# A change to a kernel

A Trainium2 kernel in raw Bass. Each change is traced through the code before it is run; then its result is given, and at the end why.

## The inputs

From the reference program:

~~~python
kernel_name = 'mk_cond_resid_d4_seqx_r2_4bebe5'
~~~

The reference program's inputs, by name, type and shape:

~~~text
x: float32 [32, 128, 2048]
cond_128: float32 [32, 128]
fside_S_0: float32 [128]
L0_cond_W0: float32 [128, 128]
L0_cond_b0: float32 [128]
L0_cond_W1: float32 [128, 128]
L0_cond_b1: float32 [128]
L0_cond_W2: float32 [128, 8]
L0_cond_b2: float32 [8]
L0_cond_weight: float32 [8, 128, 128, 1]
L0_cond_bias_k: float32 [8, 128]
L1_cond_weight: float32 [128, 32, 9]
L1_cond_c_weight: float32 [128, 128]
L2_cond_W0: float32 [128, 128]
L2_cond_b0: float32 [128]
L2_cond_W1: float32 [128, 128]
L2_cond_b1: float32 [128]
L2_cond_W2: float32 [128, 8]
L2_cond_b2: float32 [8]
L2_cond_weight: float32 [8, 128, 128, 1]
L2_cond_bias_k: float32 [8, 128]
L3_cond_W0: float32 [128, 128]
L3_cond_b0: float32 [128]
L3_cond_W1: float32 [128, 128]
L3_cond_b1: float32 [128]
L3_cond_W2: float32 [128, 8]
L3_cond_b2: float32 [8]
L3_cond_weight: float32 [8, 128, 128, 1]
L3_cond_bias_k: float32 [8, 128]
~~~

## The kernel

This version passes the check below. Parts that the changes do not touch are left out, as marked.

~~~python
import itertools
from contextlib import ExitStack
import concourse.bass as bass
from concourse import mybir
F32 = mybir.dt.float32
F32R = mybir.dt.float32r
ALU = mybir.AluOpType
ACT = mybir.ActivationFunctionType
AX_X = mybir.AxisListType.X
P = 128
B = 32
L = 2048
K = 8
PH = 4
G = 4
CG = P // G
T = L // PH
TAPS = 9
SHIFTS = 3
TAPMATS = SHIFTS * PH
NL = 3
OG = 16
NOG = P // OG
HO = OG // 2
HALF_ROWS = P // 2
# ... lines 26 to 38 stand in the diff
LAST_WAIT = 5
# ... lines 40 to 46 stand in the diff
    return slice(CG * g, CG * (g + 1))
# ... lines 48 to 54 stand in the diff
        def sem(name):
            return ctx.enter_context(nc.semaphore(name))
        def two(name, shape, dt=F32):
            return [sb(f"{name}{j}", shape, dt) for j in range(2)]
        x_sb = two("x_sb", [P, G, T])
        x_hi = two("x_hi", [P, PER, T], F32R)
        x_lo = two("x_lo", [P, PER, T], F32R)
        x1_hi = two("x1_hi", [P, PH, T + 2], F32R)
        x1_lo = two("x1_lo", [P, PH, T + 2], F32R)
        x2_hi = two("x2_hi", [P, G, T], F32R)
        x2_lo = two("x2_lo", [P, G, T], F32R)
        y_all = sb("y_all", [P, YBUFS, PER, T])
        a0_hi = two("a0_hi", [P, G, P], F32R)
# ... lines 68 to 75 stand in the diff
        conv_lo = sb("conv_lo", [P, TAPMATS, P], F32R)
        c0_all = sb("c0_all", [P, B])
        d_all = sb("d_all", [P, B, G])
        e_all = sb("e_all", [P, B])
        consts_sb = sb("consts_sb", [P, P + OG + HO + G + CG])
# ... lines 81 to 89 stand in the diff
        hid0 = sb("hid0", [P, NL, B])
        hid1 = sb("hid1", [P, NL, B])
        lmax = sb("lmax", [B, NL])
        lsub = sb("lsub", [B, NL, K])
# ... lines 94 to 100 stand in the diff
        c2_att = sb("c2_att", [P, NOG, B])
        def by_og(flat, at):
            return flat[:, at:at + NOG * P].rearrange("p (g m) -> p g m", g=NOG)
        m_flat = m_all[:].rearrange("p n m -> p (n m)")
        mix_f = [by_og(m_flat, NOG * P * n) for n in range(NL)]
# ... lines 106 to 112 stand in the diff
        mix_parts = [[by_og(x2_flat[half][n // 2], NOG * P * (n % 2)) for half in range(2)] for n in range(NL)]
        def by_batch(flat, at):
            return flat[:, at:at + B * HO].rearrange("p (b o) -> p b o", b=B)
        spread = [[by_batch(b[:].rearrange("p j m -> p (j m)"), 0) for b in (conv_hi, conv_lo)]]
        spread += [[by_batch(x2_flat[half][1], NOG * P + B * HO * n) for half in range(2)] for n in range(NL - 1)]
        a23_all = [y_all[:].rearrange("p s q t -> p (s q t)").rearrange("p (n m) -> p n m", n=B), m_all]
        cond_sb = net_sb[:, N_COND:N_COND + B]
# ... lines 120 to 125 stand in the diff
        cv_ps = banks("cv_ps", G)
        aux_ps = banks("aux_ps", G)
        net_loaded = sem("net_loaded")
        net2_loaded = sem("net2_loaded")
        consts_loaded = sem("consts_loaded")
        mix_loaded = [sem(f"mix_loaded{n}") for n in range(NL)]
        bias_loaded = sem("bias_loaded")
        conv_loaded = sem("conv_loaded")
        e_loaded = sem("e_loaded")
        x_loaded = [sem(f"x_loaded{j}") for j in range(2)]
        x_first = [sem(f"x_first{j}") for j in range(2)]
# ... lines 137 to 142 stand in the diff
        h_made = [sem(f"h{n}_made") for n in range(2)]
        gelus = [sem(f"gelus{n}") for n in range(2)]
# ... lines 145 to 152 stand in the diff
        att_t_made = sem("att_t_made")
        att_t_ready = sem("att_t_ready")
        spread_hi = [sem(f"spread_hi{n}") for n in range(NL)]
# ... lines 156 to 162 stand in the diff
        bias_out = sem("bias_out")
        c2_att_ready = sem("c2_att_ready")
        e_made = sem("e_made")
        e_out = sem("e_out")
        m_made = sem("m_made")
        m_out = sem("m_out")
        zero_cols = sem("zero_cols")
        conv_split = sem("conv_split")
        a0_split = sem("a0_split")
        m_split = sem("m_split")
        x_hi_done = sem("x_hi_done")
# ... lines 174 to 178 left out
        x2_hi_done = sem("x2_hi_done")
        x2_lo_done = sem("x2_lo_done")
        y_done = sem("y_done")
        y_out = sem("y_out")
        last_out = sem("last_out")
        prep_ps = [cv_ps[:, 2, :], cv_ps[:, 3, :], cv_ps[:, 0, :], cv_ps[:, 1, :]]
        RING = len(prep_ps)
        def mix_bank(n, half):
            return prep_ps[(2 * n + half) % RING]
        def mix_columns(n, half):
            layer, j = n // ROUNDS, ROUND * OG * (n % ROUNDS)
# ... lines 190 to 197 stand in the diff
        att_ps = [aux_ps[:, 0, 0:B], aux_ps[:, 1, 0:B], aux_ps[:, 1, B:2 * B]]
        block = ctx.enter_context(nc.Block())
        @block.sync
        def _(sp):
            def load_half(n, h):
                sp.dma_start(x_sb[n % 2][:, PER * h:PER * (h + 1)],
                             x[n, :, PER * h:PER * (h + 1), :]).then_inc(x_first[h], DMA)
# ... lines 205 to 224 stand in the diff
                    sp.wait_ge(y_out, PH * (B - 1) + p // 2 + 1)
                else:
                    sp.wait_ge(last_out, p // 2 + 1)
                sp.dma_start(out[B - 1, :, p, :], y_all[:, k % YBUFS, p % PER]).then_inc(stored[k % YBUFS], DMA)
            def store(n, h):
                k = HALVES * n + h
                sp.wait_ge(y_out, PH * n + PER * (h + 1))
# ... lines 232 to 259 stand in the diff
                replicate_m(n // 2 + 1, part)
                if n + 4 < B:
                    load(n + 4)
                if 0 <= n - 1 < B - 1:
                    store(n - 1, 0)
                    store(n - 1, 1)
            for p in range(PH):
                store_last(p)
            for j in range(YBUFS):
                parts = HALVES * B // YBUFS + (j in [(HALVES * (B - 1) + h) % YBUFS for h in range(HALVES)])
# ... lines 270 to 299 stand in the diff
                    pe.matmul(prep_ps[RING - 1][:, 0:P], w0_sb[:, 0, :], w0_sb[:, 1, :], start=True, stop=True)
            def bias_d():
                pe.wait_ge(bias_loaded, 2 * DMA)
                for g in range(G):
# ... lines 304 to 324 stand in the diff
                    pe.wait_ge(mix_out_v, MIXES)
                    pe.wait_ge(mix_out_a, MIXES)
                wait(pe, m_out, m + 1 - RING)
                for k in range(QUAD):
                    n = QUAD * m + k
                    mm = pe.matmul(prep_ps[m % RING][:, P * k:P * (k + 1)], a23_all[0][:, n, :], a23_all[1][:, n, :],
                                   start=True, stop=True)
                mm.then_inc(m_made, 1)
            def bias_e():
                pe.wait_ge(c2_att_ready, 1)
                pe.wait_ge(bias_out, 2)
                for n in range(1, NL):
                    pe.matmul(e_ps, bias_sb[:, n, :], att_t[:, n, :], start=(n == 1), stop=False)
                for g in range(NOG):
                    mm = pe.matmul(e_ps, w3_sb[:, g, :], c2_att[:, g, :], start=False, stop=(g == NOG - 1))
                mm.then_inc(e_made, 1)
            def layer0_steps(n, p):
                if n == 0 and p == 0:
                    pe.wait_ge(att_split, 4)
# ... lines 344 to 347 left out
                i, steps = 0, 3 * G
                for g in range(G):
# ... lines 350 to 352 left out
                    for w, a in ((a0_hi, x_hi), (a0_lo, x_hi), (a0_hi, x_lo)):
                        mm = pe.matmul(aux_ps[:, p, :], w[n % 2][rows(p), g, :], a[h][rows(p), g % PER, :],
                                       start=(i == 0), stop=(i == steps - 1))
                        i += 1
                        if i == steps:
                            mm.then_inc(l0_done, 1)
                        yield
            def conv_steps(n, g):
                if n == 0 and g == 0:
                    pe.wait_ge(conv_split, 2)
                    pe.wait_ge(zero_cols, 4)
                    pe.wait_ge(m_out, B // QUAD)
# ... lines 365 to 367 left out
                for j in range(TAPMATS):
                    s, q = j // PH, j % PH
                    for w, a in ((conv_hi, x1_hi), (conv_lo, x1_hi), (conv_hi, x1_lo)):
                        mm = pe.matmul(cv_ps[:, g, :], w[rows(g), j, :], a[n % 2][rows(g), q, s:s + T],
                                       start=(i == 0), stop=(i == steps - 1))
                        i += 1
                        if i == steps:
                            mm.then_inc(conv_done, 1)
                        yield
            def out_bank(n, p):
                return (cv_ps if n == B - 1 else aux_ps)[:, p, :]
            def out_steps(n, p):
# ... lines 380 to 385 left out
                i, steps = 0, 3 * G
                for g in range(G):
                    for w, a in ((m_hi, x2_hi), (m_lo, x2_hi), (m_hi, x2_lo)):
                        mm = pe.matmul(out_bank(n, p), w[n % 2][rows(p), g, :], a[n % 2][rows(p), g, :],
                                       start=(i == 0), stop=(i == steps - 1))
                        i += 1
                        if i == steps:
                            mm.then_inc(y_done, 1)
                        yield
            def lane(g):
                for _ in range(LAG * g):
                    yield
                for n in range(B - 1):
                    yield from layer0_steps(n + 1, g)
                    conv = conv_steps(n, g)
                    if 0 < n < B - 2:
                        yield from itertools.islice(conv, CONV_A)
                        yield from out_steps(n - 1, g)
                    yield from conv
                yield from out_steps(B - 3, g)
                yield from conv_steps(B - 1, g)
                yield from out_steps(B - 2, g)
                for _ in range(LAST_WAIT - LAG * g):
                    yield
                yield from out_steps(B - 1, g)
# ... lines 411 to 489 stand in the diff
                    act.wait_ge(l0_done, PH * n + p + 1)
                    nc.scalar.activation(x1_hi[n % 2][:, p, 1:T + 1], aux_ps[:, p, :], ACT.Identity,
                                         bias=c0_all[:, n:n + 1]).then_inc(x1_hi_done, 1)
            def x2_out(n):
                for g in range(G):
                    act.wait_ge(conv_done, PH * n + g + 1)
                    nc.scalar.activation(x2_hi[n % 2][:, g, :], cv_ps[:, g, :], ACT.Identity,
                                         bias=d_all[:, n, g:g + 1]).then_inc(x2_hi_done, 1)
            def evacuate_y(n, phases=range(PH)):
                for p in phases:
                    k = HALVES * n + p // PER
                    if p % PER == 0:
                        wait(act, stored[k % YBUFS], DMA * (k // YBUFS))
                    act.wait_ge(y_done, PH * n + p + 1)
# ... lines 504 to 524 stand in the diff
                    x2_out(n - 1)
                if n + 1 < B:
                    x1_out(n + 1)
                if 0 < n < B - 2:
                    evacuate_y(n - 1)
            evacuate_y(B - 3)
            x2_out(B - 1)
            evacuate_y(B - 2)
            evacuate_y(B - 1, range(0, PH, 2))
        @block.gpsimd
        def _(pool):
            nc.gpsimd.memset(ones_sb[:], 1.0).then_inc(ones_set, 1)
            for j in range(2):
                for buf in (x1_hi[j], x1_lo[j]):
                    nc.gpsimd.memset(buf[:, :, 0:T + 2:T + 1].bitcast(F32), 0.0).then_inc(zero_cols, 1)
            def add_identity(n):
# ... lines 541 to 561 stand in the diff
                nc.gpsimd.tensor_tensor(a0_lo[n % 2][:], src, a0_hi[n % 2][:].bitcast(F32),
# ... lines 563 to 570 stand in the diff
                nc.gpsimd.tensor_tensor(m_lo[n % 2][:], src, m_hi[n % 2][:].bitcast(F32),
# ... lines 572 to 586 stand in the diff
                centre = conv_f[:, PH + q, rows(q)]
                nc.gpsimd.tensor_tensor(centre, centre, eye32_sb, ALU.add).then_inc(pool_chain, 1)
            pool.wait_ge(pool_chain, PH)
            pool.wait_ge(mix_made, ROUNDS)
            nc.gpsimd.tensor_copy(conv_hi[:], conv_f[:]).then_inc(conv_split, 1)
            pool.wait_ge(conv_split, 1)
            nc.gpsimd.tensor_tensor(conv_lo[:], conv_f[:], conv_hi[:].bitcast(F32), ALU.subtract).then_inc(conv_split, 1)
            split_a0(0)
            split_a0(1)
            for n in range(B):
                if n + 2 < B:
# ... lines 598 to 600 left out
        def _(dve):
            steps = [0]
            def after(ins):
                steps[0] += 1
                ins.then_inc(chain, 1)
                dve.wait_ge(chain, steps[0])
            def mix_evacuate(n):
                dve.wait_ge(mix_made, n + 1)
                nc.vector.tensor_copy(mix_columns(n, 0),
                                      mix_bank(n, 0).rearrange("p (g b o) -> p g b o", g=ROUND,
                                                               b=B)).then_inc(mix_out_v, 1)
            def split_x_lo(n, h):
                dve.wait_ge(x_hi_done, HALVES * n + h + 1)
                nc.vector.tensor_tensor(x_lo[h][:], x_sb[n % 2][:, PER * h:PER * (h + 1)], x_hi[h][:].bitcast(F32),
                                        ALU.subtract).then_inc(x_lo_done, 1)
            def split_x(n, h):
                dve.wait_ge(x_loaded[n % 2], DMA * ((n + 1) // 2 if n % 2 else n // 2))
                wait(dve, l0_done, PH * n)
                nc.vector.tensor_copy(x_hi[h][:], x_sb[n % 2][:, PER * h:PER * (h + 1)]).then_inc(x_hi_done, 1)
                split_x_lo(n, h)
            def x1_out(n):
                for p in range(PH):
                    dve.wait_ge(x1_hi_done, PH * n + p + 1)
                    nc.vector.scalar_tensor_tensor(x1_lo[n % 2][:, p, 1:T + 1], aux_ps[:, p, :], c0_all[:, n:n + 1],
                                                   x1_hi[n % 2][:, p, 1:T + 1].bitcast(F32), ALU.add,
                                                   ALU.subtract).then_inc(x1_lo_done, 1)
            def x2_out(n):
                for g in range(G):
                    dve.wait_ge(x2_hi_done, PH * n + g + 1)
# ... lines 630 to 681 stand in the diff
                                    fside_sb.unsqueeze(2).to_broadcast([P, G, B]), ALU.add).then_inc(bias_out, 1)
# ... lines 683 to 697 stand in the diff
            split_x(1, 1)
            for n in range(B + 1):
                if 0 < n:
                    x2_out(n - 1)
                if n + 1 < B:
                    x1_out(n + 1)
                if n + 2 < B:
                    split_x(n + 2, 0)
                    split_x(n + 2, 1)
            for p in range(1, PH, 2):
                k = HALVES * (B - 1) + p // PER
                dve.wait_ge(stored[k % YBUFS], DMA * (k // YBUFS))
# ... lines 710 to 716 stand in the diff
    from concourse.bass_utils import run_bass_kernel_spmd
    a = {n: np.asarray(v) for n, v in inputs.items()}
    layers = ("L0", "L2", "L3")
    def stack(name, axis):
        return np.stack([a[f"{n}_cond_{name}"] for n in layers], axis=axis)
    taps = a["L1_cond_weight"].reshape(G, CG, CG, TAPS)
    conv = np.zeros((G, CG, SHIFTS, PH, PH, CG), np.float32)
    for s in range(SHIFTS):
        for q in range(PH):
            for p in range(PH):
                k = PH * (s - 1) + q - p + TAPS // 2
                if 0 <= k < TAPS:
                    conv[:, :, s, q, p, :] = taps[:, :, :, k].transpose(0, 2, 1)
    def by_phase(m):
        m = m.reshape(m.shape[0], G, 1, CG)
        return np.broadcast_to(m, (m.shape[0], G, PH, CG)).reshape(m.shape[0], G, P)
    def by_columns(m):
        return m.reshape(K, NOG, 2, HO, P).transpose(2, 0, 3, 1, 4).reshape(P, NOG, P)
    w = [a[f"{n}_cond_weight"][..., 0] for n in layers]
# ... lines 736 to 743 stand in the diff
                                  np.tile(np.eye(CG, dtype=np.float32), (G, 1))], axis=1),
        "mix": np.stack([by_columns(w[0]), by_columns(w[1].transpose(0, 2, 1)), by_columns(w[2])], axis=1),
        "bias": np.concatenate([stack("bias_k", 1).reshape(K, NL * P), np.broadcast_to(
            a["L2_cond_bias_k"].reshape(K, NOG, 2, 1, HO), (K, NOG, 2, K, HO)).reshape(K, NOG * P)], axis=1),
        "w3": by_columns(w[2].transpose(0, 2, 1)),
        "conv": conv.reshape(P, TAPMATS, P),
        "c_weight": by_phase(a["L1_cond_c_weight"].T),
    }
    nc = bacc.Bacc("TRN2", target_bir_lowering=False, num_devices=1)
    arrays, args = {}, []
    for name in _INS:
        v = np.ascontiguousarray(laid[name])
        arrays[f"in_{name}_dram"] = v
        args.append(nc.dram_tensor(f"in_{name}_dram", v.shape, mybir.dt.from_np(v.dtype), kind="ExternalInput").ap())
    args.append(nc.dram_tensor("out_dram", (B, P, PH, T), F32, kind="ExternalOutput").ap())
    cond_resid_kernel(nc, *args)
    got = run_bass_kernel_spmd(nc, [arrays], core_ids=[0]).results[0]["out_dram"]
    return np.ascontiguousarray(got.transpose(0, 1, 3, 2)).reshape(B, P, L)
~~~

## The check

Each version is built for the chip and then run in the instruction-level simulator with its race detector on. The run must end, and the outputs must be finite and agree with the reference within bounds. A version can fail by a data race, a semaphore race, a deadlock, NaN or inf, wrong values, a read of memory that it has not written, or a refusal by the build. The simulator fills memory that was never written with NaN and refuses most reads of bytes that still belong to an earlier tile.

## Change 1, to the kernel above

~~~diff
--- before.py
+++ after.py
@@ -26,13 +26,11 @@
 ROUND = 2
 ROUNDS = NOG // ROUND
 MIXES = NL * ROUNDS
-NETS = (range(0, 1), range(1, NL))
 DMA = 16
 PAIR = 2
 QUAD = 4
 HALVES = 2
 PER = PH // HALVES
-REP_DMAS = G * PH
 YBUFS = 4
 CONV_A = 18
 LAG = 3
@@ -40,7 +38,8 @@
 N_COND, N_W0, N_B0, N_B1 = 0, B, B + NL * P, B + NL * P + NL
 N_W1 = N_B1 + NL
 N_W2 = N_W1 + NL * P
-NET_COLS = N_W2 + NL * K
+N_B2 = N_W2 + NL * K
+NET_COLS = N_B2 + NL * K
 def half_rows(h):
     return slice(HALF_ROWS * h, HALF_ROWS * (h + 1))
 def rows(g):
@@ -48,7 +47,7 @@
 def wait(eng, semaphore, value):
     if value > 0:
         eng.wait_ge(semaphore, value)
-def cond_resid_kernel(nc, x, net, b2, consts, mix, bias, conv, c_weight, w3, out):
+def cond_resid_kernel(nc, x, net, consts, mix, bias, conv, c_weight, w3, out):
     with ExitStack() as ctx:
         def sb(name, shape, dt=F32):
             return ctx.enter_context(nc.sbuf_tensor(name, shape, dt))
@@ -68,8 +67,8 @@
         a0_lo = two("a0_lo", [P, G, P], F32R)
         m_hi = two("m_hi", [P, G, P], F32R)
         m_lo = two("m_lo", [P, G, P], F32R)
-        a0_rep = sb("a0_rep", [P, 2, PAIR, G, P])
-        m_rep = sb("m_rep", [P, 2, PAIR, G, P])
+        a0_rep = sb("a0_rep", [P, 2, G, PAIR, P])
+        m_rep = sb("m_rep", [P, 2, G, PAIR, P])
         a0_all = sb("a0_all", [P, B, P])
         m_all = sb("m_all", [P, B, P])
         conv_hi = sb("conv_hi", [P, TAPMATS, P], F32R)
@@ -81,9 +80,10 @@
         eye_sb, diagonal_sb = consts_sb[:, 0:P], consts_sb[:, P:P + OG]
         mask_sb = consts_sb[:, P + OG:P + OG + HO]
         fside_sb, eye32_sb = consts_sb[:, P + OG + HO:P + OG + HO + G], consts_sb[:, P + OG + HO + G:]
+        a0_dram = nc.dram_tensor("a0_pairs", [B // PAIR, P, PAIR * P], F32).ap()
+        m_dram = nc.dram_tensor("m_pairs", [B // PAIR, P, PAIR * P], F32).ap()
         conv_f = sb("conv_f", [P, TAPMATS, P])
         cw_sb = sb("cw_sb", [P, G, P])
-        b2_sb = sb("b2_sb", [1, NL * K])
         bias_sb = sb("bias_sb", [K, NL, P])
         att3_sb = sb("att3_sb", [P, B])
         ones_sb = sb("ones_sb", [1, B])
@@ -94,7 +94,8 @@
         lexp = sb("lexp", [B, NL, K])
         lsum = sb("lsum", [B, NL])
         linv = sb("linv", [B, NL])
-        att = sb("att", [B, NL, 2, K, HO])
+        exps = sb("exps", [B, NL, 2, K, HO])
+        inverses = sb("inverses", [B, NL, B])
         att_hi = sb("att_hi", [P, NL, B], F32R)
         att_lo = sb("att_lo", [P, NL, B])
         att_t = sb("att_t", [K, NL, B])
@@ -106,7 +107,7 @@
         mix_diagonal = [m_flat[:, NOG * P * n:NOG * P * n + NOG * (P + OG)].rearrange(
             "p (g m) -> p g m", g=NOG)[:, :, 0:OG] for n in range(NL)]
         bias2_rows = by_og(m_flat, NOG * P * NL)[0:K]
-        rep_flat = m_rep[:].rearrange("p s k g m -> p (s k g m)")
+        rep_flat = m_rep[:].rearrange("p s g k m -> p (s g k m)")
         net_sb = rep_flat[:, 0:NET_COLS]
         w3_sb = by_og(rep_flat, NOG * P)
         x2_flat = [[b[:].rearrange("p g t -> p (g t)") for b in pair] for pair in (x2_hi, x2_lo)]
@@ -120,6 +121,7 @@
         w0_sb = net_sb[:, N_W0:N_W0 + NL * P].rearrange("p (n m) -> p n m", n=NL)
         w1_sb = net_sb[:, N_W1:N_W1 + NL * P].rearrange("p (n m) -> p n m", n=NL)
         w2_sb = net_sb[:, N_W2:N_W2 + NL * K].rearrange("p (n k) -> p n k", n=NL)
+        b2_sb = net_sb[0:1, N_B2:N_B2 + NL * K]
         b0_sb, b1_sb = net_sb[:, N_B0:N_B0 + NL], net_sb[:, N_B1:N_B1 + NL]
         def banks(name, n):
             return ctx.enter_context(nc.psum_tensor(name, [P, n, T], F32))
@@ -137,6 +139,8 @@
         a0_rep_loaded = [sem(f"a0_rep_loaded{j}") for j in range(2)]
         m_rep_loaded = [sem(f"m_rep_loaded{j}") for j in range(2)]
         stored = [sem(f"stored{j}") for j in range(YBUFS)]
+        a0_saved = [sem(f"a0_saved{j}") for j in range(2)]
+        m_saved = [sem(f"m_saved{j}") for j in range(2)]
         ones_set = sem("ones_set")
         chain = sem("chain")
         pool_chain = sem("pool_chain")
@@ -145,8 +149,8 @@
         logits_made = sem("logits_made")
         logits_less_max = sem("logits_less_max")
         exp_done = sem("exp_done")
-        att_ready = sem("att_ready")
-        linv_made = sem("linv_made")
+        exps_ready = sem("exps_ready")
+        inverse_made = sem("inverse_made")
         att_made = sem("att_made")
         att_split = sem("att_split")
         att3_ready = sem("att3_ready")
@@ -156,7 +160,7 @@
         spread_lo = [sem(f"spread_lo{n}") for n in range(NL)]
         mix_split = [sem(f"mix_split{n}") for n in range(NL)]
         mix_made = sem("mix_made")
-        mix_eyed = sem("mix_eyed")
+        mix_eyed = [sem(f"mix_eyed{n}") for n in range(NL)]
         mix_out_v = sem("mix_out_v")
         mix_out_a = sem("mix_out_a")
         c_made = sem("c_made")
@@ -190,8 +194,7 @@
             to = a0_all if layer == 0 else a23_all[layer - 1]
             return to[:, :, j:j + ROUND * OG].rearrange("p b (g h o) -> p h g b o", g=ROUND, h=2)[:, half]
         h_ps = [[cv_ps[:, h, 0:B]] + [aux_ps[:, 2 + h, B * n:B * (n + 1)] for n in range(NL - 1)] for h in range(2)]
-        logits_ps = [cv_ps[0:B, 2, 0:K].rearrange("b (n k) -> b n k", k=K),
-                     aux_ps[0:B, 2, 128:128 + (NL - 1) * K].rearrange("b (n k) -> b n k", k=K)]
+        logits_ps = cv_ps[0:B, 2, 0:NL * K].rearrange("b (n k) -> b n k", k=K)
         d_ps = aux_ps[:, 3, 96:96 + G * B].rearrange("p (g n) -> p g n", g=G)
         c2_ps = aux_ps[:, 3, 256:256 + NOG * B].rearrange("p (g n) -> p g n", g=NOG)
         c0_ps, e_ps = aux_ps[:, 2, 256:256 + B], aux_ps[:, 2, 256 + B:256 + 2 * B]
@@ -205,20 +208,24 @@
             def load(n):
                 wait(sp, x_lo_done, HALVES * (n - 1))
                 sp.dma_start(x_sb[n % 2][:], x[n]).then_inc(x_loaded[n % 2], DMA)
-            def replicate(src, dst, loaded, pair, phases):
+            def save(src, scratch, first, last, saved):
+                sp.dma_start(scratch[first:last].rearrange("q p x -> p q x"),
+                             src[:, PAIR * first:PAIR * last, :].rearrange("p (q n) m -> p q (n m)",
+                                                                           n=PAIR)).then_inc(saved, DMA)
+            def replicate(scratch, dst, loaded, pair, phases):
                 for p in phases:
-                    for g in range(G):
-                        sp.dma_start(dst[rows(p), pair % 2, :, g, :],
-                                     src[rows(g), PAIR * pair:PAIR * (pair + 1), :]).then_inc(loaded[pair % 2], DMA)
+                    sp.dma_start(dst[rows(p), pair % 2].rearrange("c g n m -> c g (n m)"),
+                                 scratch[pair].rearrange("(g c) x -> c g x", g=G)).then_inc(loaded[pair % 2], DMA)
             def replicate_a0(pair, phases):
                 if pair < B // PAIR:
+                    sp.wait_ge(a0_saved[min(pair, 1)], DMA)
                     wait(sp, a0_split, 2 * PAIR * (pair - 1))
-                    replicate(a0_all, a0_rep, a0_rep_loaded, pair, phases)
+                    replicate(a0_dram, a0_rep, a0_rep_loaded, pair, phases)
             def replicate_m(pair, phases):
                 if pair < B // PAIR:
-                    sp.wait_ge(m_out, PAIR * pair // QUAD + 1)
+                    sp.wait_ge(m_saved[min(PAIR * pair // QUAD, 1)], DMA)
                     wait(sp, m_split, 2 * PAIR * (pair - 1))
-                    replicate(m_all, m_rep, m_rep_loaded, pair, phases)
+                    replicate(m_dram, m_rep, m_rep_loaded, pair, phases)
             def store_last(p):
                 k = HALVES * (B - 1) + p // PER
                 if p % 2 == 0:
@@ -232,28 +239,32 @@
                 sp.dma_start(out[n, :, PER * h:PER * (h + 1), :], y_all[:, k % YBUFS]).then_inc(stored[k % YBUFS], DMA)
             sp.dma_start(net_sb[:, :N_W1], net[:, :N_W1]).then_inc(net_loaded, DMA)
             sp.dma_start(net_sb[:, N_W1:], net[:, N_W1:]).then_inc(net2_loaded, DMA)
-            sp.dma_start(mix_f[0], mix[:, 0]).then_inc(mix_loaded[0], DMA)
-            sp.dma_start(b2_sb[:], b2).then_inc(net2_loaded, DMA)
             sp.dma_start(consts_sb[:], consts).then_inc(consts_loaded, DMA)
-            sp.dma_start(mix_f[1], mix[:, 1]).then_inc(mix_loaded[1], DMA)
+            for n in range(NL):
+                sp.dma_start(mix_f[n], mix[:, n]).then_inc(mix_loaded[n], DMA)
             sp.dma_start(cw_sb[:], c_weight).then_inc(bias_loaded, DMA)
             sp.dma_start(bias_sb[:], bias[:, :NL * P].rearrange("k (n m) -> k n m", n=NL)).then_inc(bias_loaded, DMA)
-            sp.dma_start(mix_f[2], mix[:, 2]).then_inc(mix_loaded[2], DMA)
             load_half(0, 0)
             load_half(0, 1)
+            sp.dma_start(conv_f[:], conv).then_inc(conv_loaded, DMA)
             sp.dma_start(bias2_rows, bias[:, NL * P:].rearrange("k (g m) -> k g m", g=NOG)).then_inc(e_loaded, DMA)
             sp.dma_start(w3_sb, w3).then_inc(e_loaded, DMA)
-            sp.dma_start(conv_f[:], conv).then_inc(conv_loaded, DMA)
             load(1)
             sp.wait_ge(mix_out_v, ROUNDS)
             sp.wait_ge(mix_out_a, ROUNDS)
+            save(a0_all, a0_dram, 0, 1, a0_saved[0])
             replicate_a0(0, range(PH))
+            save(a0_all, a0_dram, 1, B // PAIR, a0_saved[1])
             replicate_a0(1, range(PH))
             load(2)
+            sp.wait_ge(m_out, 1)
+            save(m_all, m_dram, 0, QUAD // PAIR, m_saved[0])
             sp.wait_ge(e_made, 1)
             sp.wait_ge(bias_out, 2)
             replicate_m(0, range(PH))
             load(3)
+            sp.wait_ge(m_out, B // QUAD)
+            save(m_all, m_dram, QUAD // PAIR, B // PAIR, m_saved[1])
             for n in range(B):
                 part = range(PER * (n % 2), PER * (n % 2 + 1))
                 replicate_a0(n // 2 + 2, part)
@@ -270,30 +281,27 @@
                 sp.wait_ge(stored[j], DMA * parts)
         @block.tensor
         def _(pe):
-            def hidden(layer, nets):
-                pe.wait_ge(net2_loaded if layer else net_loaded, 2 * DMA if layer else DMA)
-                for n in nets:
-                    if layer:
-                        pe.wait_ge(gelus[0], n + 1)
-                    w, a = (w1_sb[:, n, :], hid0[:, n, :]) if layer else (w0_sb[:, n, :], cond_sb)
-                    pe.matmul(h_ps[layer][n], w, a, start=True, stop=True).then_inc(h_made[layer], 1)
-            def logits(part):
-                nets = NETS[part]
-                ps = logits_ps[part]
+            def hidden(layer, n):
+                pe.wait_ge(net2_loaded if layer else net_loaded, DMA)
+                if layer:
+                    pe.wait_ge(gelus[0], n + 1)
+                w, a = (w1_sb[:, n, :], hid0[:, n, :]) if layer else (w0_sb[:, n, :], cond_sb)
+                pe.matmul(h_ps[layer][n], w, a, start=True, stop=True).then_inc(h_made[layer], 1)
+            def logits():
                 pe.wait_ge(ones_set, 1)
-                pe.matmul(ps.rearrange("b n k -> b (n k)"), ones_sb[:], b2_sb[:, K * nets.start:K * nets.stop],
-                          start=True, stop=False, skip_group_check=True)
-                for n in nets:
+                pe.matmul(logits_ps.rearrange("b n k -> b (n k)"), ones_sb[:], b2_sb, start=True, stop=False,
+                          skip_group_check=True)
+                for n in range(NL):
                     pe.wait_ge(gelus[1], n + 1)
-                    mm = pe.matmul(ps[:, n - nets.start, :], hid1[:, n, :], w2_sb[:, n, :], start=False, stop=True,
+                    mm = pe.matmul(logits_ps[:, n, :], hid1[:, n, :], w2_sb[:, n, :], start=False, stop=True,
                                    skip_group_check=True)
                 mm.then_inc(logits_made, 1)
-            def attention(part):
-                pe.wait_ge(consts_loaded, DMA)
-                pe.wait_ge(att_ready, NETS[part].stop)
-                for n in NETS[part]:
-                    mm = pe.matmul(att_ps[n], att[:, n].rearrange("b h k o -> b (h k o)"), eye_sb[0:B, 0:B], start=True,
-                                   stop=True)
+            def attention(nets):
+                for n in nets:
+                    pe.wait_ge(exps_ready, n + 1)
+                    pe.wait_ge(inverse_made, n + 1)
+                    mm = pe.matmul(att_ps[n], exps[:, n].rearrange("b h k o -> b (h k o)"), inverses[:, n, :],
+                                   start=True, stop=True)
                 mm.then_inc(att_made, 1)
             def warm(n):
                 for _ in range(n):
@@ -304,21 +312,19 @@
                     pe.matmul(d_ps[:, g, :], cw_sb[:, g, :], cond_sb, start=True, stop=True)
             def mixture(n):
                 layer, j = n // ROUNDS, n % ROUNDS
-                if j == 0:
-                    pe.wait_ge(mix_split[layer], 2)
-                    pe.wait_ge(spread_hi[layer], 1)
                 wait(pe, mix_out_v, n - 1)
                 wait(pe, mix_out_a, n - 1)
                 (w_hi, w_lo), (a_hi, a_lo) = mix_parts[layer], spread[layer]
-                for i in range(ROUND):
-                    for k, (w, a) in enumerate(((w_hi, a_hi), (w_lo, a_hi), (w_hi, a_lo))):
-                        if j == 0 and i == 0 and k == 2:
-                            pe.wait_ge(spread_lo[layer], 1)
+                for k, (w, a) in enumerate(((w_hi, a_hi), (w_lo, a_hi), (w_hi, a_lo))):
+                    if j == 0:
+                        pe.wait_ge(mix_split[layer], min(k, 1) + 1)
+                        pe.wait_ge((spread_hi, spread_lo)[k // 2][layer], 1)
+                    for i in range(ROUND):
                         for h in range(2):
                             mm = pe.matmul(mix_bank(n, h)[:, B * HO * i:B * HO * (i + 1)],
                                            w[half_rows(h), ROUND * j + i, :],
-                                           a[half_rows(h)].rearrange("p b o -> p (b o)"), start=(k == 0),
-                                           stop=(k == 2))
+                                           a[half_rows(h)].rearrange("p b o -> p (b o)"), start=(k == 0 and i == 0),
+                                           stop=(k == 2), skip_group_check=True)
                 mm.then_inc(mix_made, 1)
             def quad_product(m):
                 if m == 0:
@@ -411,79 +417,58 @@
             def in_turn(quads):
                 while sum([next(q, True) is None for q in quads]):
                     pass
-            hidden(0, NETS[0])
-            hidden(0, NETS[1])
-            hidden(1, NETS[0])
-            logits(0)
-            hidden(1, NETS[1])
+            for n in range(NL):
+                hidden(0, n)
+            for n in range(NL):
+                hidden(1, n)
+            logits()
             warm(3)
-            attention(0)
-            warm(2)
-            mixture(0)
-            logits(1)
-            mixture(1)
-            bias_d()
-            mixture(2)
-            attention(1)
+            attention(range(1))
+            attention(range(1, NL))
             for n in range(NL):
-                mm = pe.matmul(aux_ps[0:K, 1, 128 + B * n:128 + B * (n + 1)], att[:, n, 0, :, 0], eye_sb[0:B, 0:B],
+                mm = pe.matmul(aux_ps[0:K, 1, 128 + B * n:128 + B * (n + 1)], lexp[:, n, :], inverses[:, n, :],
                                start=True, stop=True)
             mm.then_inc(att_t_made, 1)
-            mixture(3)
+            for n in range(MIXES):
+                mixture(n)
+            bias_d()
             pe.wait_ge(att_t_ready, 1)
             pe.matmul(c0_ps, bias_sb[:, 0, :], att_t[:, 0, :], start=True, stop=True)
-            mixture(4)
-            mixture(5)
             pe.wait_ge(e_loaded, 2 * DMA)
             for g in range(NOG):
                 mm = pe.matmul(c2_ps[:, g, :], bias2_rows[:, g, :], att_t[:, 1, :], start=True, stop=True)
             mm.then_inc(c_made, 1)
-            for n in range(6, 10):
-                mixture(n)
+            quad_product(0)
             bias_e()
-            mixture(10)
-            mixture(11)
             in_turn([layer0_steps(0, p) for p in range(PH)])
-            for m in range(B // QUAD):
+            for m in range(1, B // QUAD):
                 quad_product(m)
             in_turn([lane(g) for g in range(G)])
         @block.scalar
         def _(act):
             def gelu(layer, n):
                 bias, to = ((b0_sb, hid0), (b1_sb, hid1))[layer]
-                act.wait_ge(h_made[layer], NETS[min(n, 1)].stop)
+                act.wait_ge(h_made[layer], NL if n else 1)
                 nc.scalar.activation(to[:, n, :], h_ps[layer][n], ACT.Gelu, bias=bias[:, n:n + 1]).then_inc(gelus[layer], 1)
-            def exponents(part):
-                nets = NETS[part]
-                act.wait_ge(logits_less_max, part + 1)
-                nc.scalar.activation(lexp[:, nets.start:nets.stop], lsub[:, nets.start:nets.stop],
-                                     ACT.Exp).then_inc(exp_done, 1)
-            def normalise(part):
-                for n in NETS[part]:
-                    act.wait_ge(exp_done, part + 1)
-                    act.wait_ge(linv_made, part + 1)
-                    nc.scalar.activation(att[:, n], lexp[:, n, :].unsqueeze(1).unsqueeze(3).to_broadcast([B, 2, K, HO]), ACT.Identity,
-                                         scale=linv[:, n:n + 1]).then_inc(att_ready, 1)
             def mix_evacuate(n):
                 act.wait_ge(mix_made, n + 1)
                 nc.scalar.activation(mix_columns(n, 1),
                                      mix_bank(n, 1).rearrange("p (g b o) -> p g b o", g=ROUND, b=B),
                                      ACT.Identity).then_inc(mix_out_a, 1)
+            for layer in range(2):
+                for n in range(NL):
+                    gelu(layer, n)
+            act.wait_ge(logits_less_max, 1)
+            nc.scalar.activation(lexp[:], lsub[:], ACT.Exp).then_inc(exp_done, 1)
+            act.wait_ge(exp_done, 1)
             for n in range(NL):
-                gelu(0, n)
-            gelu(1, 0)
-            exponents(0)
-            normalise(0)
-            for n in NETS[1]:
-                gelu(1, n)
-            exponents(1)
-            mix_evacuate(0)
-            normalise(1)
+                nc.scalar.activation(exps[:, n], lexp[:, n, :].unsqueeze(1).unsqueeze(3).to_broadcast([B, 2, K, HO]),
+                                     ACT.Identity).then_inc(exps_ready, 1)
             def split_x_hi(h):
                 act.wait_ge(x_first[h], DMA)
                 nc.scalar.activation(x_hi[h][:], x_sb[0][:, PER * h:PER * (h + 1)], ACT.Identity).then_inc(x_hi_done, 1)
             def split_mix_hi(n):
-                act.wait_ge(mix_eyed, n + 1)
+                act.wait_ge(mix_eyed[n], 1)
                 nc.scalar.activation(mix_parts[n][0], mix_f[n], ACT.Identity).then_inc(mix_split[n], 1)
             def x1_out(n):
                 for p in range(PH):
@@ -504,21 +489,26 @@
                     bank = cv_ps if n == B - 1 else aux_ps
                     nc.scalar.activation(y_all[:, k % YBUFS, p % PER, :], bank[:, p, :], ACT.Identity,
                                          bias=e_all[:, n:n + 1]).then_inc(y_out, 1)
-            for n in range(1, ROUNDS):
-                mix_evacuate(n)
-            split_mix_hi(2)
-            mix_evacuate(4)
-            split_x_hi(0)
-            mix_evacuate(5)
-            split_x_hi(1)
-            for n in range(6, MIXES):
-                mix_evacuate(n)
-            act.wait_ge(bias_out, 2)
-            x1_out(0)
-            for m in range(B // QUAD):
+            def m_evacuate(m):
                 act.wait_ge(m_made, m + 1)
                 nc.scalar.activation(m_all[:, QUAD * m:QUAD * (m + 1), :].rearrange("p n m -> p (n m)"),
                                      prep_ps[m % RING], ACT.Identity).then_inc(m_out, 1)
+            split_mix_hi(1)
+            mix_evacuate(0)
+            mix_evacuate(1)
+            split_mix_hi(2)
+            mix_evacuate(2)
+            mix_evacuate(3)
+            split_x_hi(0)
+            mix_evacuate(4)
+            split_x_hi(1)
+            for n in range(5, MIXES):
+                mix_evacuate(n)
+            m_evacuate(0)
+            act.wait_ge(bias_out, 2)
+            x1_out(0)
+            for m in range(1, B // QUAD):
+                m_evacuate(m)
             act.wait_ge(e_out, 1)
             for n in range(B):
                 if 0 < n:
@@ -541,21 +531,21 @@
                 pool.wait_ge(mix_loaded[n], DMA)
                 nc.gpsimd.tensor_tensor(mix_diagonal[n], mix_diagonal[n],
                                         diagonal_sb.unsqueeze(1).to_broadcast([P, NOG, OG]),
-                                        ALU.add).then_inc(mix_eyed, 1)
+                                        ALU.add).then_inc(mix_eyed[n], 1)
             def spread_part(layer, half):
                 src = (att_hi[:].bitcast(F32), att_lo[:])[half][:, layer, :]
                 nc.gpsimd.tensor_tensor(spread[layer][half], src.unsqueeze(2).to_broadcast([P, B, HO]),
                                         mask_sb.unsqueeze(1).to_broadcast([P, B, HO]),
                                         ALU.mult).then_inc((spread_hi, spread_lo)[half][layer], 1)
             def split_mix_lo(n):
-                pool.wait_ge(mix_eyed, n + 1)
+                pool.wait_ge(mix_eyed[n], 1)
                 pool.wait_ge(mix_split[n], 1)
                 nc.gpsimd.tensor_tensor(mix_parts[n][1], mix_f[n], mix_parts[n][0].bitcast(F32),
                                         ALU.subtract).then_inc(mix_split[n], 1)
             def split_a0(n):
                 pair = n // PAIR
-                src = a0_rep[:, pair % 2, n % PAIR]
-                pool.wait_ge(a0_rep_loaded[pair % 2], DMA * REP_DMAS * (pair // 2 + 1))
+                src = a0_rep[:, pair % 2, :, n % PAIR, :]
+                pool.wait_ge(a0_rep_loaded[pair % 2], DMA * PH * (pair // 2 + 1))
                 wait(pool, l0_done, PH * (n - 1))
                 nc.gpsimd.tensor_copy(a0_hi[n % 2][:], src).then_inc(a0_split, 1)
                 pool.wait_ge(a0_split, 2 * n + 1)
@@ -563,8 +553,8 @@
                                         ALU.subtract).then_inc(a0_split, 1)
             def split_m(n):
                 pair = n // PAIR
-                src = m_rep[:, pair % 2, n % PAIR]
-                pool.wait_ge(m_rep_loaded[pair % 2], DMA * REP_DMAS * (pair // 2 + 1))
+                src = m_rep[:, pair % 2, :, n % PAIR, :]
+                pool.wait_ge(m_rep_loaded[pair % 2], DMA * PH * (pair // 2 + 1))
                 wait(pool, y_done, PH * (n - 1))
                 nc.gpsimd.tensor_copy(m_hi[n % 2][:], src).then_inc(m_split, 1)
                 pool.wait_ge(m_split, 2 * n + 1)
@@ -572,15 +562,13 @@
                                         ALU.subtract).then_inc(m_split, 1)
             pool.wait_ge(consts_loaded, DMA)
             add_identity(0)
+            split_mix_lo(0)
             add_identity(1)
-            pool.wait_ge(att_split, 2)
-            spread_part(0, 1)
             add_identity(2)
             split_mix_lo(1)
             pool.wait_ge(att_split, 4)
-            for n in range(1, NL):
-                spread_part(n, 0)
-                spread_part(n, 1)
+            spread_part(2, 0)
+            spread_part(2, 1)
             split_mix_lo(2)
             pool.wait_ge(conv_loaded, DMA)
             for q in range(PH):
@@ -630,52 +618,46 @@
                     nc.vector.scalar_tensor_tensor(x2_lo[n % 2][:, g, :], cv_ps[:, g, :], d_all[:, n, g:g + 1],
                                                    x2_hi[n % 2][:, g, :].bitcast(F32), ALU.add,
                                                    ALU.subtract).then_inc(x2_lo_done, 1)
-            def less_maximum(part):
-                nets = slice(NETS[part].start, NETS[part].stop)
-                dve.wait_ge(logits_made, part + 1)
-                after(nc.vector.tensor_reduce(lmax[:, nets], logits_ps[part], AX_X, ALU.max))
-                nc.vector.tensor_tensor(lsub[:, nets], logits_ps[part],
-                                        lmax[:, nets].unsqueeze(2).to_broadcast([B, len(NETS[part]), K]),
-                                        ALU.subtract).then_inc(logits_less_max, 1)
-            def inverse_sums(part):
-                nets = slice(NETS[part].start, NETS[part].stop)
-                dve.wait_ge(exp_done, part + 1)
-                after(nc.vector.tensor_reduce(lsum[:, nets], lexp[:, nets], AX_X, ALU.add))
-                nc.vector.reciprocal(linv[:, nets], lsum[:, nets]).then_inc(linv_made, 1)
             def split_att(part, src, nets):
-                dve.wait_ge(att_made, part + 1)
                 nc.vector.tensor_copy(att_hi[:, nets], src).then_inc(att_split, 1)
                 dve.wait_ge(att_split, 2 * part + 1)
                 nc.vector.tensor_tensor(att_lo[:, nets], src, att_hi[:, nets].bitcast(F32),
                                         ALU.subtract).then_inc(att_split, 1)
-            less_maximum(0)
-            dve.wait_ge(mix_eyed, 1)
+            def spread_part(layer, half, src):
+                nc.vector.tensor_tensor(spread[layer][half], src.unsqueeze(2).to_broadcast([P, B, HO]),
+                                        mask_sb.unsqueeze(1).to_broadcast([P, B, HO]),
+                                        ALU.mult).then_inc((spread_hi, spread_lo)[half][layer], 1)
+            dve.wait_ge(mix_eyed[0], 1)
             nc.vector.tensor_copy(mix_parts[0][0], mix_f[0]).then_inc(mix_split[0], 1)
-            inverse_sums(0)
-            dve.wait_ge(mix_split[0], 1)
-            nc.vector.tensor_tensor(mix_parts[0][1], mix_f[0], mix_parts[0][0].bitcast(F32),
-                                    ALU.subtract).then_inc(mix_split[0], 1)
+            dve.wait_ge(logits_made, 1)
+            after(nc.vector.tensor_reduce(lmax[:], logits_ps, AX_X, ALU.max))
+            nc.vector.tensor_tensor(lsub[:], logits_ps, lmax[:].unsqueeze(2).to_broadcast([B, NL, K]),
+                                    ALU.subtract).then_inc(logits_less_max, 1)
+            dve.wait_ge(consts_loaded, DMA)
+            dve.wait_ge(exp_done, 1)
+            after(nc.vector.tensor_reduce(lsum[:], lexp[:], AX_X, ALU.add))
+            after(nc.vector.reciprocal(linv[:], lsum[:]))
+            for n in range(NL):
+                nc.vector.tensor_scalar(inverses[:, n, :], eye32_sb[0:B], linv[:, n:n + 1], None,
+                                        ALU.mult).then_inc(inverse_made, 1)
+            dve.wait_ge(att_made, 1)
+            spread_part(0, 0, att_ps[0])
             split_att(0, att_ps[0], 0)
-            dve.wait_ge(consts_loaded, DMA)
-            dve.wait_ge(att_split, 1)
-            nc.vector.tensor_tensor(spread[0][0], att_hi[:, 0, :].bitcast(F32).unsqueeze(2).to_broadcast([P, B, HO]),
-                                    mask_sb.unsqueeze(1).to_broadcast([P, B, HO]), ALU.mult).then_inc(spread_hi[0], 1)
-            dve.wait_ge(mix_eyed, 2)
-            nc.vector.tensor_copy(mix_parts[1][0], mix_f[1]).then_inc(mix_split[1], 1)
-            less_maximum(1)
-            mix_evacuate(0)
-            inverse_sums(1)
-            mix_evacuate(1)
-            mix_evacuate(2)
+            dve.wait_ge(att_split, 2)
+            spread_part(0, 1, att_lo[:, 0, :])
+            dve.wait_ge(att_made, 2)
             dve.wait_ge(att_t_made, 1)
+            spread_part(1, 0, att_ps[1])
             split_att(1, aux_ps[:, 1, 0:2 * B].rearrange("p (n b) -> p n b", b=B), slice(1, NL))
+            dve.wait_ge(att_split, 4)
+            spread_part(1, 1, att_lo[:, 1, :])
             nc.vector.tensor_copy(att3_sb[:], att_ps[2]).then_inc(att3_ready, 1)
             nc.vector.tensor_copy(att_t[:], aux_ps[0:K, 1, 128:128 + NL * B].rearrange("k (n b) -> k n b",
                                                                                       n=NL)).then_inc(att_t_ready, 1)
-            mix_evacuate(3)
+            for n in range(MIXES):
+                mix_evacuate(n)
             split_x_lo(0, 0)
-            mix_evacuate(4)
-            mix_evacuate(5)
+            split_x_lo(0, 1)
             dve.wait_ge(c_made, 1)
             nc.vector.tensor_copy(c0_all[:], c0_ps).then_inc(bias_out, 1)
             nc.vector.tensor_tensor(d_all[:].rearrange("p n g -> p g n"), d_ps,
@@ -683,15 +665,8 @@
             dve.wait_ge(att3_ready, 1)
             nc.vector.tensor_tensor(c2_att[:], c2_ps, att3_sb[:].unsqueeze(1).to_broadcast([P, NOG, B]),
                                     ALU.mult).then_inc(c2_att_ready, 1)
-            mix_evacuate(6)
-            mix_evacuate(7)
-            split_x_lo(0, 1)
-            mix_evacuate(8)
-            mix_evacuate(9)
             dve.wait_ge(e_made, 1)
             nc.vector.tensor_copy(e_all[:], e_ps).then_inc(e_out, 1)
-            mix_evacuate(10)
-            mix_evacuate(11)
             dve.wait_ge(bias_out, 2)
             x1_out(0)
             split_x(1, 0)
@@ -710,7 +685,7 @@
                 dve.wait_ge(y_done, PH * (B - 1) + p + 1)
                 nc.vector.tensor_scalar(y_all[:, k % YBUFS, p % PER, :], cv_ps[:, p, :], e_all[:, B - 1:B], None,
                                         ALU.add).then_inc(last_out, 1)
-_INS = ["x", "net", "b2", "consts", "mix", "bias", "conv", "c_weight", "w3"]
+_INS = ["x", "net", "consts", "mix", "bias", "conv", "c_weight", "w3"]
 def kernel(**inputs):
     import numpy as np
     import concourse.bacc as bacc
@@ -736,8 +711,9 @@
     laid = {
         "x": a["x"].reshape(B, G, CG, T, PH).transpose(0, 4, 2, 1, 3).reshape(B, P, G, T),
         "net": np.concatenate([a["cond_128"].T, stack("W0", 1).reshape(P, NL * P), stack("b0", 1), stack("b1", 1),
-                               stack("W1", 1).reshape(P, NL * P), stack("W2", 1).reshape(P, NL * K)], axis=1),
-        "b2": stack("b2", 0).reshape(1, NL * K),
+                               stack("W1", 1).reshape(P, NL * P), stack("W2", 1).reshape(P, NL * K),
+                               np.concatenate([stack("b2", 0).reshape(1, NL * K),
+                                               np.zeros((P - 1, NL * K), np.float32)])], axis=1),
         "consts": np.concatenate([np.eye(P, dtype=np.float32), np.eye(OG, dtype=np.float32).reshape(2, 1, HO, OG).repeat(K, 1).reshape(P, OG),
                                   np.tile(np.eye(HO, dtype=np.float32), (2 * K, 1)),
                                   by_phase(a["fside_S_0"].reshape(1, P))[0].T,
~~~

### Trace

Step 1. The hunks in order.
- Constants: `NETS` and `REP_DMAS` go; `N_B2` is added and `NET_COLS` grows by 24.
- `a0_rep` and `m_rep` become `[P, 2, G, PAIR, P]`.
- DRAM scratches `a0_pairs` and `m_pairs` appear; `b2_sb` moves into `net_sb`; `att` is replaced by `exps` and `inverses`.
- Semaphores `a0_saved`, `m_saved`, `exps_ready` and `inverse_made` are added, and `mix_eyed` becomes a list. `logits_ps` becomes one region in `cv_ps` bank 2.
- Sync: `save` is added, `replicate` reads DRAM, and the loads are reordered.
- PE: all layers of the net run at once, `attention` multiplies by a diagonal, `mixture` changes its waits and loop order, and the c0/c2 products come after all twelve mixtures.
- ACT: the gelu order changes, `exps` is made, `split_mix_hi(1)` is added, evacuations are reordered and `m_evacuate(0)` comes early.
- Pool: `split_mix_lo(0)` is added, and spreads cover layer 2 only.
- DVE: spreads cover layers 0 and 1, `inverses` are made, and all twelve `mix_evacuate` calls run before the `c_made` wait.
- Host: `b2` becomes row 0 of extra `net` columns.

Step 2. Net columns. N_B0 = 32+384 = 416, N_B1 = 419, N_W1 = 422, N_W2 = 806, N_B2 = 830, NET_COLS = 854. `w3_sb` starts at `NOG * P` = 1024 of the same `rep_flat`, so there is no overlap. The host concatenates 32+384+3+3+384+24+24 = 854 columns. The second net DMA covers `N_W1:`, which includes b2, and `hidden(1, n)` waits `net2_loaded` for DMA before `logits()` reads it.

Step 3. Do the attention operands exist when read? ACT makes `exps[:, n]` after `exp_done`. DVE reduces, takes the reciprocal under `after`, and writes `inverses[:, n, :]` from `eye32_sb[0:B]`, rows 0 to 31 of the tiled 32-identity, after `consts_loaded`. PE waits `exps_ready` and `inverse_made` for n+1. exps [32,128] against the diagonal [32,32] gives att_ps[n] as [128,32], with 1/sum applied per batch. The att_t product reads `lexp` after the third `exps_ready`, which follows `exp_done`. These values are sound.

Step 4. PSUM during attention. att_ps[0] is aux bank 0, while att_ps[1], att_ps[2] and att_t are in bank 1. DVE reads bank 0 after `att_made` 1 while PE writes bank 1. DVE touches bank 1 only after `att_made` 2 and `att_t_made` 1. No collision occurs here.

Step 5. `mixture` flags. `start=(k == 0 and i == 0)` clears the bank on two row halves that go to two different banks, `mix_bank(n, 0)` and `mix_bank(n, 1)`. For i = 1, k = 0, the columns have clear bits, so the write overwrites. For k = 1 and 2 it accumulates. The Trainium skill's PSUM page gives this as a working idiom: the first-matmul flag only on the first matmul in the bank, with later groups on disjoint columns. Values hold.

Step 6. Semaphore `mix_split[n]`: hi increments first (DVE for 0, ACT for 1 and 2), and Pool's lo waits for 1. PE waits 1 at k=0 and 2 at k=1. `spread_hi` and `spread_lo` each have one producer per layer. `mix_bank` reuse: mixture(n) waits n-1 on both out semaphores, which covers mixture(n-2), the last user of the same pair of banks. No cycle: Pool's `att_split` 4 depends on DVE, which depends on PE's attention and att_t, all issued before mixture(0).

Step 7. Scratch traffic. `save(a0_all, a0_dram, 0, 1, ...)` follows `mix_out_v` and `mix_out_a` at 4, and pair 0 waits `a0_saved[0]`. Later pairs wait `a0_saved[1]`. For m, pairs 0 and 1 map to `m_saved[0]`, which holds pairs 0 to 1 after `m_out` 1; others wait `m_saved[1]` after `m_out` 8. Four DMAs per pair match `DMA * PH`. Each DRAM read waits for the write's full count.

Step 8. The moved c2 product. Which bytes does it read? `bias2_rows = by_og(m_flat, NOG * P * NL)[0:K]`, and `m_flat` is `m_all`. The offset is 8·128·3 = 3072, so it covers columns 3072 to 4095 of `m_all` on partitions 0 to 7, i.e. batches 24 to 31.
Who else writes them? `mix_columns` uses `a23_all[layer - 1]`, and for n = 8 to 11 the layer is 2, so the target is `m_all`. The slice `to[:, :, j:j + ROUND * OG]` spans every batch and every partition. Mixture 8 writes within each batch columns 0 to 31, mixture 9 columns 32 to 63, and so on. For batches 24 to 31 these are the bytes of `bias2_rows`.

Step 9. Is there an order? Formerly PE ran c2 after mixture(5), and both evacuators could only reach n = 8 after `mix_made` 9, which PE reached after c2. Now PE runs `for n in range(MIXES): mixture(n)`, then `bias_d()`, then `pe.wait_ge(e_loaded, 2 * DMA)` and the c2 matmuls.
mixture(10) waits `mix_out_v` and `mix_out_a` at 9, so evacuation 8 has finished before c2 begins; mixture(11) waits 10, so evacuation 9 has too. DVE's `for n in range(MIXES): mix_evacuate(n)` runs before `dve.wait_ge(c_made, 1)`. ACT's `for n in range(5, MIXES)` has no `c_made` wait either. Evacuations 10 and 11 wait only on `mix_made`, so nothing orders evacuation 11 against the c2 reads of the same bytes.

Step 10. The DMA side. The load into `bias2_rows` increments `e_loaded`, and only PE waits for it, after mixture(11). mix_evacuate(8) waits for `mix_made` 9, whose chain includes `mix_loaded`, `consts_loaded` and the net, but never `e_loaded`. The Trainium skill's DMA page says DMA completion is not FIFO per issuing engine, and the waits on those other loads' semaphores, all issued earlier, prove nothing about this one. DMA write against DVE and ACT write is unordered on every schedule. The data is destroyed as well: c2 reads mixture columns in place of bias rows.

Step 11. The remaining overlays. `mix_f[0..2]` in `m_all` are consumed by both splits before mixture(8) through `mix_split`. `spread[0]` in `conv_hi`/`conv_lo` is overwritten by Pool only after `mix_made` 4. quad_product(0) waits for all evacuations, and `m_evacuate(0)` writes batches 0 to 3, while later quads read other batches. Some `layer0_steps` wait lines are left out, so nothing is claimed about e_ps in bank 2.

Step 12. Weighing. The rest traces cleanly. The `bias2_rows` overlay loses its ordering: its DMA write and its matmul reads are both unordered with layer 2 evacuations. Wrong values would also follow, but the unordered accesses are met first under a race detector. The forecast is a data race on `m_all` columns 3072 to 4095, with wrong values as the second possibility.

Verdict before the run: it fails with a data race (chance of passing: 4 in 100).

### Result

The version failed with a data race.

~~~text
RaceCondition: Single-core race (core 0)
WRITE(m_all) without proper synchronization with prior op WRITE(m_all) that updates e_loaded to 16, but this WRITE only waited on e_loaded >= 0. The prior op is SDMA packets on HWDGE queue of SP (qSPDynamicHW) engines 0,1,2,3,4,5,6,7 (#11 on engine 0).
Prior Instruction I-63 :  SP DMACopy out=[dt.float32@m_all_set+3072:[[4096, 8], [1, 1024]]] in=[dt.float32@in_bias_dram_set+384:[[1408, 8], [1, 1024]]] queue=qSPDynamicHW mode=Copy oob_is_err=True cce_op=AluOpType.bypass single_packet=False ant_dge_precooked=True  update:S[e_loaded]+=16
Current Instruction I-10920 : DVE TensorCopy wait:S[mix_made]>=9 out=[dt.float32@m_all_set:[[4096, 128], [16, 2], [128, 32], [1, 8]]] in=[dt.float32@cv_ps_set+1024:[[2048, 128], [1, 512]]]  update:S[mix_out_v]++1
~~~

## Trying a fix

Steps 8 to 10 found this: I-63 loads `bias2_rows` at `m_all` column 3072 and raises `e_loaded`; I-10920 is `mix_evacuate(8)`, waiting only `mix_made` 9. Placing the c2 block before mixture(8) puts both the load and its reads behind that count for both evacuators.

~~~diff
--- before.py
+++ after.py
@@ -430,5 +430,5 @@
                                start=True, stop=True)
             mm.then_inc(att_t_made, 1)
-            for n in range(MIXES):
+            for n in range(2 * ROUNDS):
                 mixture(n)
             bias_d()
@@ -439,4 +439,6 @@
                 mm = pe.matmul(c2_ps[:, g, :], bias2_rows[:, g, :], att_t[:, 1, :], start=True, stop=True)
             mm.then_inc(c_made, 1)
+            for n in range(2 * ROUNDS, MIXES):
+                mixture(n)
             quad_product(0)
             bias_e()
~~~

Evacuations 8 to 11 now need a `mix_made` count that PE raises after its `e_loaded` wait and all c2 reads. No cycle appears: the e loads precede every SP wait, and DVE gives `att_t_ready` before its evacuations. The c0, c2 and d results stay in `aux_ps` banks 2 and 3, which the mixtures do not touch. The remaining risk is a second fault hidden behind the first, mainly in the reordered start or in left-out waits. Chance of passing: 86 in 100.

The patched version passed the check.

The run confirms that the load, the c2 reads and the layer 2 evacuations are now ordered; the patched version was not run on a chip. The patch cures the fault. It gives up one part of the change, c2 after all twelve mixtures: PE may now wait for `e_loaded` between `mixture(7)` and `mixture(8)`. A buffer of its own for `bias2_rows` would serve too, if SBUF has room.

## Why change 1 failed

The rule comes from the code and the message: a compute engine that overwrites bytes that a DMA has filled must be ordered after that DMA's completion, and after the last read of what it brought. The Trainium skill's DMA page adds that only the full semaphore count shows that data has landed. Before the change, PE's wait and c2 stood after `mixture(5)`, ahead of the ninth count of `mix_made`. A chip would be harmed too (not run): either mixture columns replace bias rows, or a late DMA overwrites mixture weights.

The trace in hindsight. Steps 8 to 10 decided it: the overlap in `m_all`, the moved wait, and the unordered load. Recounted, 3072, batches 24 to 31 and the waits at 9 and 10 hold. Step 10 overstates with "c2 reads mixture columns in place of bias rows": that holds only if the load lands before the evacuations; landing after them, it leaves c2 those rows and destroys mixture weights instead. Step 12 is too wide where it calls the matmul reads unordered with the layer 2 evacuations: by step 9 that holds for evacuations 10 and 11 alone, while 8 and 9 are ordered before c2, which is the wrong way round. Step 11 places the splits of `mix_f[2]` before `mixture(8)`, but PE waits for the second one inside it, at `k == 1`; the evacuations still follow both splits, since they wait for its `mix_made`. The second fault of step 9, c2 reads against the last evacuations, is not in the message and likely real; the patched version closes it as well, since PE issues c2 before `mixture(8)`. Step 11 left the unprinted lines of `layer0_steps` open, and the passing run met no fault there.

To carry over. When a matmul and its load wait are moved later on PE, list every buffer that its operands share with other data, and check that each later writer of those bytes still follows the load's semaphore and the last read.
